# A change to a kernel

A Trainium2 kernel in raw Bass. Each change is traced through the code before it is run; then its result is given, and at the end why.

## The inputs

The reference program's inputs, by name, type and shape:

~~~text
x: float32 [8, 256, 512]
ctx_2048: float32 [8, 256, 512]
L0_attn_Wq: float32 [512, 2048]
L0_attn_Wk: float32 [512, 512]
L0_attn_Wv: float32 [512, 512]
L0_attn_Wo: float32 [2048, 512]
L0_attn_bo: float32 [512]
L0_xattn_ssm_kernel: float32 [32, 512]
L0_xattn_D: float32 [32]
L0_ffn_w_gate_up: float32 [4096, 512]
L0_ffn_w_proj: float32 [512, 2048]
~~~

## The kernel

This version passes the check below. Parts that the changes do not touch are left out, as marked.

~~~python
import itertools
from contextlib import ExitStack
import concourse.bass as bass
import numpy as np
from concourse import mybir
F32 = mybir.dt.float32
F16 = mybir.dt.float16
BF16 = mybir.dt.bfloat16
I32 = mybir.dt.int32
U16 = mybir.dt.uint16
ALU = mybir.AluOpType
ACT = mybir.ActivationFunctionType
# ... lines 13 to 16 left out
B, S, D = 8, 256, 512
TT = S // P
DB = D // P
NH, NG, DH = 32, 8, 64
# ... lines 21 to 23 left out
K_UNITS = KV // (2 * P)
UNITS = K_UNITS + NG
LATE = 3
EARLY = UNITS - LATE
KEY_UNITS = {0: 0, 5: 1}
QUERY_UNITS = {n: g for g, n in enumerate(n for n in range(UNITS) if n not in KEY_UNITS)}
# ... lines 30 to 68 left out
def decoder_layer(nc, x, ctx_pairs, wq, wk, wv, wo, bo, kern, dcoef, w_gu, w_p, rope_cos, rope_sin, key_bias, query_bias,
                  ident, out):
    x2_d = nc.dram_tensor("x2_scratch", (B * S, D), F32).ap()
    halves_d = nc.dram_tensor("unit_halves", (UNITS, 4, HALF, REP, S), F16).ap()
# ... lines 73 to 84 left out
    with ExitStack() as stack:
# ... lines 86 to 90 left out
        bank = stack.enter_context(nc.psum_tensor("bank", [P, 8, 512], F32))
# ... lines 92 to 267 left out
        unit_turned = sem("unit_turned")
# ... lines 269 to 272 left out
        unit_in = [sem(f"unit_in{n}") for n in range(UNITS)]
        v_ready = sem("v_ready")
# ... lines 275 to 288 left out
        pv_free = sem("pv_free")
# ... lines 290 to 309 left out
        y_free = sem("y_free")
        halved = sem("halved")
        mix_done = sem("mix_done")
        ones_done = sem("ones_done")
        first_staged = sem("first_staged")
        first_mixed = sem("first_mixed")
        staged = sem("staged")
        to_filled = sem("to_filled")
        planes_done = sem("planes_done")
        planes_in = sem("planes_in")
        rows_done = sem("rows_done")
        x3_done = sem("x3_done")
        h3_done = sem("h3_done")
        t3_filled = sem("t3_filled")
        h3_hi_done = sem("h3_hi_done")
        h3_lo_done = sem("h3_lo_done")
        h3_in = sem("h3_in")
        up_filled = sem("up_filled")
        silu_done = sem("silu_done")
        hid_done = sem("hid_done")
        square_done = sem("square_done")
        sqsum_done = sem("sqsum_done")
        sqsum_joined = sem("sqsum_joined")
        sum_filled = sem("sum_filled")
        sum_turned = sem("sum_turned")
        rms_turned = sem("rms_turned")
        mean_done = sem("mean_done")
        rms_done = sem("rms_done")
        hn_done = sem("hn_done")
        hn_hi_done = sem("hn_hi_done")
        hn_lo_done = sem("hn_lo_done")
        down_filled = sem("down_filled")
        y_done = sem("y_done")
        out_stored = sem("out_stored")
        N_ROPE = 2
        FIRST_QUANT_STORES, QUANT_STORES = 16 * (1 + FIRST_PT), 16 * (1 + WQT - GUT)
        FIRST_LOADS, LOADS = 16 * (1 + FIRST_PT // PT_OF_BLOCK), 16 * 2
# ... lines 347 to 353 stand in the diff
        FIRST_OUT, FIRST_TURN3, OUT = 0, 2, 6
        TAIL_SUM_AT, TAIL_BOTH = 5, 3 * HB // 4
        PLACED_K, PLACED_Q = 16 * 3, 16 * 2
        QUANT_STEPS = 11
        THRESHOLDS, DIGITS = 4, 8
        TURN = 512
        GU_TURNS = 2 * HID // TURN
# ... lines 361 to 367 stand in the diff
            return PV_BANKS[g % 2]
        STORES = UNITS // 2
        X2_BANKS, X2_EARLY = SC_BANKS, (B - 1) * TT
        X2_LOADS = (range(0, 4), range(4, X2_EARLY))
        X2_BEHIND_OUTPUT = {3: range(0, 3), 5: range(8, 11), 6: range(11, X2_EARLY)}
        X2_BEHIND_VALUES = {6: range(3, 5), 7: range(5, 8)}
        X2_BEHIND_NORMALISE = {4: range(0, 4), 5: range(4, 7), 6: range(7, 9), 7: range(9, X2_EARLY)}
        def x2_bank(n):
            return X2_BANKS[n % 3] if n < X2_EARLY else (PV_BANKS[1], SUM_BANK)[n - X2_EARLY]
        def turned_x2(n):
            heads = slice(n % TT * (HM // TT), (n % TT + 1) * (HM // TT))
            return (bank[:, x2_bank(n), :].rearrange("p (l h r) -> p l h r", l=LB, r=HD), qT[:, :, n // TT, heads, :])
        LAST_X2 = B * TT - 1
        passed = sem("passed")
        def wait_apart(eng, signal, value):
            eng.wait_ge(signal, value)
            eng.sem_inc(passed, 1)
        block = stack.enter_context(nc.Block())
        @block.sync
        def _(sp):
            def load_x(b):
                sp.dma_start(xin[:], x_t[b]).then_inc(xin_in, 16)
            def load_residual(b):
                sp.dma_start(xres[:], x_t[b]).then_inc(xres_in, 16)
            def load_p_block(block, tiles):
                sp.dma_start(wffn[:, tiles, :].rearrange("p a (c d) -> p (a c) d", d=S), p_t[block]).then_inc(wffn_in, 16)
            def load_first_ffn():
                sp.dma_start(wffn[:, 0:WQT - FIRST_PT, :], gu_tiles[:, 0:WQT - FIRST_PT, :]).then_inc(wffn_in, 16)
                for block in range(FIRST_PT // PT_OF_BLOCK):
                    start = WQT - FIRST_PT + PT_OF_BLOCK * block
                    load_p_block(block, slice(start, start + PT_OF_BLOCK))
            def load_ffn(f):
                sp.dma_start(wffn[:, 0:GUT, :], gu_t[f - 1]).then_inc(wffn_in, 16)
                load_p_block(f + 1, slice(GUT, WQT))
            def store_p_tile(block, half, t):
                sp.dma_start(pq_t[block, :, 2 * half:2 * half + 2, :],
                             w_ternary[:, t, :].rearrange("p (c d) -> p c d", d=S)).then_inc(quant_stored, 16)
# ... lines 405 to 434 left out
            sp.dma_start(dcol[:], dcoef.rearrange("(h a) -> h a", a=1)).then_inc(kern_in, 16)
            load_first_ffn()
            sp.wait_ge(t_filled, TT)
            load_x(1)
            def store_unit(b, n):
                sp.wait_ge(unit_lo_done, UNITS * b + n + 1)
                sp.dma_start(halves_d[n].rearrange("c r j s -> (r j) c s"),
                             halves[:, n % 2].rearrange("p v a s -> p (v a) s")).then_inc(unit_stored[n % 2], 16)
            def place(dst, n, heads, components, rows):
                sp.dma_start(dst[rows:rows + len(components) * HALF, heads, :].rearrange("p j s -> p (j s)"),
                             halves_d[n, components.start:components.stop].rearrange("c r j s -> (c r) (j s)")
                             ).then_inc(unit_in[n], 16)
            def place_unit(b, n):
                sp.wait_ge(unit_stored[n % 2], 16 * (STORES * b + n // 2 + 1))
                if n in KEY_UNITS:
                    heads = slice(REP * KEY_UNITS[n], REP * (KEY_UNITS[n] + 1))
                    place(k_high, n, heads, range(0, 2), 0)
                    place(k_high, n, heads, range(0, 2), DH)
                    place(k_low, n, heads, range(2, 4), 0)
                else:
                    heads = slice(REP * QUERY_UNITS[n], REP * (QUERY_UNITS[n] + 1))
                    place(q_both, n, heads, range(0, 4), 0)
                    place(q_high, n, heads, range(0, 2), 0)
            def place_units(b, units):
                for n in units:
                    store_unit(b, n)
                    if n > units[0]:
                        place_unit(b, n - 1)
                place_unit(b, units[-1])
            def place_early(b):
                place_units(b, range(EARLY))
            for n in range(2):
                store_unit(0, n)
            for n in range(2):
                place_unit(0, n)
            for n in range(2, UNITS):
# ... lines 471 to 482 stand in the diff
                        sp.wait_ge(w_lo_done, I_Q[(c + O_SHIFT) // 2] + 1)
                    else:
                        sp.wait_ge(w_rounded, 1)
                    sp.dma_start(wo_raw[c], wo.rearrange("(k p) n -> p k n", p=P)[:, o_rows[c], :]).then_inc(wo_in[c], 16)
            sp.wait_ge(bias_done, Q_PIECES)
            load_residual(0)
            sp.wait_ge(t_filled, 2 * TT)
            load_x(2)
            place_early(1)
            def load_head(h, p):
                src = bass.AP(kpad_d.tensor, h * (P + D) + 1, [[1, P], [1, D]])
                sp.dma_start(toep[:, p, :], src).then_inc(toep_in[p], 16)
                sp.dma_start(cpair[:, p], ctx_pairs[h]).then_inc(toep_in[p], 16)
            def next_residual(b, seen):
                sp.wait_ge(x2_stored, 16 * b)
                sp.wait_ge(ln_step, seen)
                load_residual(b)
            def late_units(b):
                for n in range(EARLY, UNITS):
                    store_unit(b, n)
                    place_unit(b, n)
            def next_share(f):
                sp.wait_ge(quant_stored, QUANT_STORES * (f - 1) + FIRST_QUANT_STORES)
                load_ffn(f)
            def turn_rows(b):
                for i in range(TT):
                    wait_apart(sp, hT_lo_done, TT * b + i + 1)
                    sp.dma_start_transpose(hT_halves[:, :, i * P:(i + 1) * P],
                                           row_halves[:, i].rearrange("p v d -> p (v d)")).then_inc(hT_in, 16)
            def next_inputs(b):
                turn_rows(b + 1)
                next_share(b)
                next_residual(b, 4 * TT * b + 4 * TT)
                load_x(b + 2)
                place_early(b + 1)
            store_x2(0)
            late_units(1)
            store_first_ffn()
            next_inputs(1)
            with sp.Fori(2, B - 2) as b:
                store_x2(b - 1)
                late_units(b)
                store_ffn(b - 1)
                next_inputs(b)
            store_x2(B - 3)
            late_units(B - 2)
            store_ffn(B - 3)
            turn_rows(B - 1)
            next_share(B - 2)
# ... lines 532 to 547 stand in the diff
            store_ffn(SHARES - 1)
            with sp.Fori(0, HM // AHEAD - 1) as n:
                for p in range(AHEAD):
                    sp.wait_ge(y_filled, AHEAD * n + p + 1)
                    load_head(AHEAD * n + p + AHEAD, p)
            def turn_halves(b, p):
                for i in range(TT):
                    wait_apart(sp, h3_lo_done, TT * b + i + 1)
                    sp.dma_start_transpose(h3_halves[p][:, :, i * P:(i + 1) * P],
                                           token_halves[:, i].rearrange("p v d -> p (v d)")).then_inc(h3_in, 16)
            def turn_planes(b):
                for i in range(TT):
                    wait_apart(sp, planes_done, TT * (b - 2) + i + 1)
                    sp.dma_start_transpose(token_planes[:, i].rearrange("p v (l d) -> p (v l) d", d=P),
                                           out_planes[:, i].rearrange("p v l s -> p (v l s)")).then_inc(planes_in, 16)
            def store_rows(b):
                sp.wait_ge(y_done, TT * (b + 1))
                sp.dma_start(out_t[b], x2r[:, bass.ds(TT * b, TT), :]).then_inc(out_stored, 16)
            sp.wait_ge(tern_in, 16 * TURNS)
            turn_planes(2)
            turn_halves(2, 0)
            store_rows(0)
            with sp.Fori(1, B // 2 - 1) as i:
                turn_planes(2 * i + 1)
                turn_halves(2 * i + 1, 1)
                store_rows(2 * i - 1)
                turn_planes(2 * i + 2)
                turn_halves(2 * i + 2, 0)
                store_rows(2 * i)
            turn_planes(B - 1)
            turn_halves(B - 1, 1)
            store_rows(B - 3)
            store_rows(B - 2)
            for i in range(TT):
                sp.wait_ge(y_done, TT * (B - 1) + i + 1)
                sp.dma_start(out_t[B - 1, :, i, :], x2r[:, TT * (B - 1) + i, :]).then_inc(out_stored, 16)
            sp.wait_ge(out_stored, 16 * (B - 1 + TT))
        @block.tensor
        def _(pe):
            def split_product(dst, pairs, first, last):
                n = len(pairs)
                for k, ((lh, ll), (rh, rl)) in enumerate(pairs):
                    pe.matmul(dst, lh, rh, start=first and k == 0, stop=False)
                    pe.matmul(dst, lh, rl, start=False, stop=False)
                    mm = pe.matmul(dst, ll, rh, start=False, stop=last and k == n - 1)
                return mm
            def turn(b, i, to=0):
                pe.wait_ge(ln_done, TT * b + i + 1)
                for k in range(DB):
                    mm = pe.transpose(bank[:, to + i, k * P:(k + 1) * P], xin[:, i, k * P:(k + 1) * P], ident_s[:])
                mm.then_inc(t_filled, 1)
            def feature_tile(dst, col):
                return split_product(dst, [((w_hi[:, k, col:col + P], w_lo[:, k, col:col + P]), (hT_hi[:, k, :], hT_lo[:, k, :]))
                                           for k in range(DB)], True, True)
            def project(b, n, first=False, to=None, between=None):
                if n == 0 and not first and to is None:
                    pe.wait_ge(hT_in, 16 * TT * (b - 1))
                elif n == 0:
                    pe.wait_ge(hT_lo_done, TT * (b + 1))
                elif to is not None and n == 2:
                    pe.wait_ge(unit_turned, UNITS * b + 1)
                elif first and n in (6, 7):
                    pe.wait_ge(v_ready, n - 5)
                elif first and n >= 8:
# ... lines 612 to 621 stand in the diff
                for t in range(2):
                    if t and between is not None:
                        top(between)
                    mm = feature_tile(bank[:, to, t * S:(t + 1) * S], col + t * P)
                mm.then_inc(unit_filled, 1)
            def project_values(b, i, first):
                if not first:
                    pe.wait_ge(wo_undone, TT * (b - 1) + i + 1)
                elif i == 1:
                    pe.wait_ge(unit_turned, 4)
                mm = split_product(bank[:, WO_BANKS[i], :],
                                   [((hT_hi[:, k, i * P:(i + 1) * P], hT_lo[:, k, i * P:(i + 1) * P]),
                                     (w_hi[:, k, NH * DH + KV:], w_lo[:, k, NH * DH + KV:])) for k in range(DB)],
                                   True, True)
                mm.then_inc(v_filled, 1)
            def scores(b, g, first=False):
                if g % REP == 0:
                    pe.wait_ge(unit_in[UNIT_OF_KEYS[g // REP]], PLACED_K * (b + 1))
                pe.wait_ge(unit_in[UNIT_OF_QUERIES[g]], PLACED_Q * (b + 1))
                if g:
                    pe.wait_ge(tanh_done, NG * b + g)
                else:
                    pe.wait_ge(unit_turned, 3 if first else UNITS * b + EARLY)
                if first and g == 0:
                    pe.wait_ge(bias_in, 16)
                if first and g % 2 == 0:
                    pe.wait_ge(bias_done, g // 2 + 1)
                def score_tiles(n):
                    for c in reversed(range(P // KW)):
                        own, keys = slice(c * KW, (c + 1) * KW), slice(n // 2 * P + c * KW, n // 2 * P + (c + 1) * KW)
                        if n < 2:
                            yield (bank[own, SC_BANKS[n], :].rearrange("p (h s) -> p h s", h=2)[:, :, c * KW:], keys,
                                   slice(REP * g + 2 * n, REP * g + 2 * n + 2), slice(c * KW, S))
                        else:
                            yield (bank[own, SC_BANKS[n], :].rearrange("p (h s) -> p h s", h=REP)[:, :, 0:(c + 1) * KW], keys,
                                   slice(REP * g, REP * (g + 1)), slice(P, P + (c + 1) * KW))
                for n in range(3):
                    for dst, keys, heads, queries in score_tiles(n):
                        pe.matmul(dst, k_high[:, g, keys], q_both[:, heads, queries], start=True, stop=False)
                for n in range(3):
                    for dst, keys, heads, queries in score_tiles(n):
                        mm = pe.matmul(dst, k_low[biased, g, keys], q_high[biased, heads, queries], start=False, stop=True)
                mm.then_inc(sc_filled, 1)
            def weigh(dst, n, weights):
                heads = [slice(j * SQ, (j + 1) * SQ) for j in range(REP)]
                for j, own in enumerate(heads):
                    pe.matmul(dst[own], weights(0), sc_first[:, n, j, :], start=True, stop=False)
                for j, own in enumerate(heads):
                    mm = pe.matmul(dst[own, P:S], weights(1), sc_second[:, n, j, :], start=False, stop=True)
                return mm
            def values(b, g, first):
                pe.wait_ge(masked, NG * b + g + 1)
                if g == 0 and first:
                    pe.wait_ge(unit_turned, 6)
# ... lines 676 to 681 stand in the diff
                    mm = weigh(bank[:, pv_bank(g), v * S:(v + 1) * S], g % 3, lambda t: value_half(t, g, v))
                mm.then_inc(pv_filled, 1)
                if first or g not in ADDED:
                    if NG * b + g:
                        pe.wait_ge(rsum_turned, NG * b + g)
                    weigh(bank[:, SUM_BANK, 0:S], g % 3, lambda t: sum_ones[:]).then_inc(sums_filled, 1)
                    return
                pe.wait_ge(keys_added, len(ADDED) * (b - 1) + ADDED.index(g) + 1)
                pe.wait_ge(rsum_turned, NG * b + g)
                for j in range(REP):
                    mm = pe.matmul(bank[j * SQ:(j + 1) * SQ, SUM_BANK, 0:P], sum_ones[:], sc_first[:, g % 3, j, 0:P], start=True, stop=True)
                for j in range(REP):
                    mm = pe.matmul(bank[j * SQ:(j + 1) * SQ, SUM_BANK, P:S], sum_ones[:], key_sum[:, ADDED.index(g) % 2, j, :], start=True, stop=True)
                mm.then_inc(sums_filled, 1)
            def output(b, g):
                pe.wait_ge(ctx_lo_done, NG * b + g + 1)
                for i in range(TT) if g else reversed(range(TT)):
                    if g == 0:
                        pe.wait_ge(unit_turned, UNITS * (b + 1) - i)
                    cols = slice(i * P, (i + 1) * P)
                    mm = split_product(bank[:, WO_BANKS[i], :],
                                       [((ctx_hi[:, c, cols], ctx_lo[:, c, cols]), (wo_hi[g][:, c - 2 * g, :], wo_lo[g][:, c - 2 * g, :]))
                                        for c in (2 * g, 2 * g + 1)], g == 0, g == NG - 1)
                    if g == NG - 1:
                        mm.then_inc(wo_filled, 1)
            def filler(b, step):
                if step < TT:
                    project_values(b, step, False)
                elif step < TT + LATE:
                    project(b, EARLY + step - TT)
                else:
                    output(b, step - WO_AFTER)
            def attend(b):
                for step in range(STEPS):
                    filler(b, step)
                    if step < NG:
                        scores(b, step)
# ... lines 719 to 722 left out
                for n in range(EARLY):
# ... lines 724 to 733 left out
            def last_batch():
                b = B - 1
                for step in range(STEPS):
# ... lines 737 to 739 left out
                    for n in X2_BEHIND_OUTPUT.get(step - WO_AFTER, ()):
# ... lines 741 to 745 left out
                    for n in X2_BEHIND_VALUES.get(step - 2, ()):
                        turn_x2(n)
                for g in range(STEPS - WO_AFTER, NG):
                    output(b, g)
                    for n in X2_BEHIND_OUTPUT.get(g, ()):
# ... lines 751 to 763 left out
            def first_batch():
# ... lines 765 to 791 left out
                for step in range(2, STEPS):
# ... lines 793 to 800 left out
                    if step == 5:
                        pe.wait_ge(unit_turned, UNITS)
                        for i in range(TT):
                            turn(1, i, WO_BANKS[0])
# ... lines 805 to 810 left out
                for n in range(4, EARLY + 1):
                    if 2 * len(AHEAD_BANKS) <= n + 2 < EARLY:
                        project(1, n + 2)
                    if n == 4:
                        pe.wait_ge(unit_turned, UNITS + len(AHEAD_BANKS))
# ... lines 816 to 835 left out
            pe.wait_ge(pv_free, NG * B)
# ... lines 837 to 884 left out
            def up(b, p, n, guarded, turned):
                if n == 0 and turned:
                    pe.wait_ge(h3_in, 16 * TT * (b - 1))
                elif n == 0:
# ... lines 889 to 962 left out
        def _(act):
# ... lines 964 to 967 left out
            def take_values(b, i):
                act.wait_ge(v_filled, TT * b + i + 1)
                act.activation(v_s[:, i, :], bank[:, WO_BANKS[i], :], ACT.Copy, scale=V_DOWN).then_inc(v_ready, 1)
# ... lines 971 to 982 left out
                act.activation(wmax_row[:, len(WO_BY_ROWS):O_PIECES], wmax_piece[:, 0:len(WO_BY_MAX)], ACT.Square).then_inc(wo_row_summed, 1)
            def high_wo(c):
                if c == 0:
                    act.wait_ge(wscale_step, SCALE_STEPS * (I_O + 1))
                    act.wait_ge(wo_in[0], 16)
                if c >= O_SHIFT:
                    act.wait_ge(wo_lo_done, c - O_SHIFT + 1)
                act.activation(wo_hi[c], wo_raw[c], ACT.Copy, scale=wscale[:, I_O:I_O + 1]).then_inc(wo_hi_done, 1)
            def high_ctx(b, g, first):
                act.wait_ge(pv_free, NG * b + g + 1)
                if g == 0 and not first:
                    act.wait_ge(wo_filled, TT * b)
                act.activation(ctx_hi[:, 2 * g:2 * g + 2, :], ctx32[:, g % 2], ACT.Copy).then_inc(ctx_hi_done, 1)
            def high_unit(b, n, first=False):
                act.wait_ge(unit_summed, UNITS * b + n + 1)
                if n >= 2 or not first:
                    act.wait_ge(unit_stored[n % 2], 16 * (STORES * b + n // 2))
                act.copy(halves[:, n % 2, 0], parts[:, n % RING, 0]).then_inc(unit_hi_done, 1)
            def round_share(f):
                act.wait_ge(wffn_in, LOADS * f + FIRST_LOADS)
                act.copy(w_bf[:], wffn[:]).then_inc(w_rounded, 1)
            def spread(f, what, dst, step, tiles):
                act.wait_ge(quant_step, QUANT_STEPS * f + step)
                act.copy(dst[:, tiles].rearrange("p t (n c) -> p t n c", c=GROUP),
                         what[:, tiles].unsqueeze(3).to_broadcast([P, tiles.stop - tiles.start, 512 // GROUP, GROUP])
                         ).then_inc(spread_done, 1)
            def soften(b, g):
                s = sc[:, g % 3]
                act.wait_ge(sc_filled, NG * b + g + 1)
                act.activation(s.rearrange("p (n c) -> p n c", n=3), bank[:, 0:3, :], ACT.Tanh,
                               scale=cap_scale[:, g // 2:g // 2 + 1]).then_inc(tanh_done, 1)
                act.wait_ge(tanh_done, NG * b + g + 1)
                act.activation(s, s, ACT.Exp, scale=CAP).then_inc(exp_done, 1)
            def attend(b):
                for step in range(STEPS):
                    if step == CUT_SLOT:
# ... lines 1019 to 1028 stand in the diff
                            act.activation(row_halves[:, i, 0], xin[:, i, :], ACT.Copy, scale=ACT_SCALE).then_inc(hT_hi_done, 1)
                    if 2 <= step < 2 + LATE:
                        high_unit(b, EARLY + step - 2)
                    if step == NG + 1:
                        round_share(b)
                act.wait_ge(sums_filled, NG * b + LAST_IN_CUT + 1)
                high_ctx(b, NG - 1, False)
                for n in range(EARLY):
                    high_unit(b + 1, n)
                    if 1 <= n < 3:
                        spread(b, gthr, w_cut, THRESHOLDS, HALVES[n - 1])
                    if 3 <= n < 5:
                        spread(b, gscale, w_by, THRESHOLDS, HALVES[n - 3])
            def take_x2(n):
                act.wait_ge(t2_filled, n + 1)
                src, dst = turned_x2(n)
                act.copy(dst[:, :, :, 0:HD], src)
                act.copy(dst[:, :, :, HD:WRAP], src[:, :, :, 0:WRAP - HD]).then_inc(qT_free, 1)
            def last_batch():
                b = B - 1
                for step in range(STEPS):
                    if step == CUT_SLOT:
# ... lines 1051 to 1060 stand in the diff
                        high_unit(b, EARLY + step - 2)
                    for n in X2_BEHIND_VALUES.get(step - 2, ()):
                        take_x2(n)
                high_ctx(b, NG - 1, False)
                for g in range(STEPS - WO_AFTER, NG):
                    for n in X2_BEHIND_OUTPUT.get(g, ()):
                        take_x2(n)
                for n in range(X2_EARLY, LAST_X2):
                    take_x2(n)
            def sum_rows(n):
                raw, hi, _ = WEIGHTS[n]
                act.wait_ge(w_in[n], 16)
                act.activation(hi, raw, ACT.Square, accum_out=wmax[:, n:n + 1]).then_inc(row_summed, 1)
                act.wait_ge(row_summed, n)
                act.activation(square_and_ones(n)[0], ident_s[:], ACT.Copy, scale=wmax[:, n:n + 1]).then_inc(row_squared, 1)
            def first_batch():
                act.wait_ge(ident_in, 16)
                act.activation(first_silu[:], ident_s[:, 0:1], ACT.Square)
                sum_rows(I_Q[0])
                high_weight(I_K)
                for i in range(TT):
                    high(0, i)
                high_weight(I_Q[0])
                sum_rows(I_Q[1])
                sum_rows(I_V)
                high_weight(I_Q[1])
                sum_rows(I_Q[2])
                high_unit(0, 0, True)
                high_weight(I_V)
                act.activation(w_hi[:, :, k_later], wk_raw[:, :, later_keys], ACT.Copy, scale=wscale[:, I_K:I_K + 1]
                               ).then_inc(later_keys_hi_done, 1)
                high_unit(0, 1, True)
                sum_rows(I_Q[3])
                high_unit(0, 2, True)
                round_share(0)
                high_weight(I_Q[2])
                high_unit(0, 3, True)
                take_values(0, 0)
                soften(0, 0)
# ... lines 1100 to 1103 left out
                soften(0, 1)
                high_unit(0, 6, True)
                for step in range(2, STEPS):
                    if step == 5:
                        for i in range(TT):
                            high(1, i, WO_BANKS[0])
                    if step < NG:
                        soften(0, step)
# ... lines 1112 to 1115 left out
                    for c in {7: (6,), 8: (7, 2), 9: (4, 5)}.get(step, ()):
# ... lines 1117 to 1124 left out
                for n in range(len(AHEAD_BANKS), EARLY):
# ... lines 1126 to 1128 left out
                    if n == EARLY - 2:
                        for tiles in HALVES:
                            spread(0, gthr, w_cut, THRESHOLDS, tiles)
                    if n == EARLY - 1:
# ... lines 1133 to 1220 left out
        def _(dve):
# ... lines 1222 to 1240 left out
            def rotate(b, n, first=False, to=None):
# ... lines 1242 to 1245 left out
                dve.wait_ge(unit_filled, UNITS * b + n + 1)
                if n >= RING or not first:
                    dve.wait_ge(unit_lo_done, UNITS * b + n - RING + 1 if n >= RING else UNITS * b)
                dve.tensor_tensor(slot[:, 0], src, cos_s[:].unsqueeze(1).to_broadcast([P, 2, S]), ALU.mult)
                dve.scalar_tensor_tensor(slot[:, 1, 0], src[:, 1], -1.0, sin_s[:], ALU.mult, ALU.mult)
                dve.tensor_tensor(slot[:, 1, 1], src[:, 0], sin_s[:], ALU.mult).then_inc(unit_turned, 1)
            def normalise(b, g, first):
                n = NG * b + g + 1
                if g or not first:
                    dve.wait_ge(pv_free, n - 1)
# ... lines 1256 to 1264 left out
                elif g == 0 and not first:
                    dve.wait_ge(x2_ready, TT * b)
                dve.wait_ge(pv_filled, n)
                dve.tensor_tensor(ctx32[:, g % 2], bank[:, pv_bank(g), :].rearrange("p (v s) -> p v s", v=2),
                                  rsumT.unsqueeze(1).to_broadcast([P, 2, S]), ALU.mult).then_inc(pv_free, 1)
            def output(b, i, dst=None):
# ... lines 1271 to 1274 left out
                dve.scalar_tensor_tensor(scratch, bank[:, WO_BANKS[i], :], undo_o[:], bo_s[:], ALU.mult, ALU.add
# ... lines 1276 to 1355 left out
            def find_above(f):
                dve.wait_ge(spread_done, 4 * f + 2)
                dve.tensor_tensor(w_ternary, w_bf[:], w_cut, ALU.is_gt).then_inc(quant_step, 1)
# ... lines 1359 to 1366 left out
            def scale_digits(f, part):
                base = QUANT_STEPS * f + DIGITS
                dve.wait_ge(quant_step, base + part)
                if part == 0:
                    dve.wait_ge(spread_done, 4 * f + 4)
                    dve.tensor_tensor(w_ternary, w_ternary, w_by, ALU.mult).then_inc(quant_step, 1)
                elif part == 1:
                    dve.tensor_tensor(w_by, w_ternary, w_bf[:], ALU.subtract).then_inc(quant_step, 1)
                else:
                    dve.tensor_tensor(w_ternary, w_bf[:], w_by, ALU.add).then_inc(quant_step, 1)
            def low_unit(b, n):
                dve.wait_ge(unit_hi_done, UNITS * b + n + 1)
                dve.tensor_tensor(halves[:, n % 2, 1], parts[:, n % RING, 0], halves[:, n % 2, 0], ALU.subtract
                                  ).then_inc(unit_lo_done, 1)
            def attend(b):
                for step in range(STEPS):
                    if step == 0:
                        find_below(b - 1)
                    if 2 <= step < 2 + LATE:
                        rotate(b, EARLY + step - 2)
                    if step == 2:
                        scale_digits(b - 1, 0)
                    if step >= 2:
                        normalise(b, step - 2, False)
                    if 2 <= step < 2 + LATE:
                        low_unit(b, EARLY + step - 2)
                    if 4 <= step < 6:
                        scale_digits(b - 1, step - 3)
                    if step == 1:
                        prepare(b + 1, 2 * TT * b)
                    if step == 7:
                        for i in range(TT):
                            statistics_of_x2(i, 2 * TT * b + TT)
                    if step == 6:
                        prepared(b + 1)
                        for i in range(TT):
                            dve.wait_ge(hT_hi_done, TT * (b + 1) + i + 1)
                            dve.scalar_tensor_tensor(row_halves[:, i, 1], xin[:, i, :], ACT_SCALE, row_halves[:, i, 0],
                                                     ALU.mult, ALU.subtract).then_inc(hT_lo_done, 1)
                for n in range(EARLY):
# ... lines 1407 to 1420 stand in the diff
                for part, tiles in enumerate(X2_LOADS):
                    if n == tiles.start:
                        dve.wait_ge(x2r_in[part], 16)
                if n == X2_EARLY:
                    dve.wait_ge(rstd_done, B + 2)
                if n >= 2 * TT:
                    dve.wait_ge(t2_filled, n - 2 * TT + 1)
                dve.tensor_scalar(hbuf[:, n % (2 * TT), :], x2r[:, n, :], ln2_mv[:, n, 0:1], ln2_rstd[:, n:n + 1],
                                  ALU.subtract, ALU.mult).then_inc(h2_done, 1)
            def last_batch():
                b = B - 1
                for step in range(STEPS):
                    if step == 0:
                        find_below(b - 1)
                    if 2 <= step < 2 + LATE:
                        rotate(b, EARLY + step - 2)
                    if step == 2:
                        scale_digits(b - 1, 0)
                    if step >= 2:
                        normalise(b, step - 2, False)
                    if 2 <= step < 2 + LATE:
                        low_unit(b, EARLY + step - 2)
                    if step == 2:
                        for i in range(TT):
                            statistics_of_x2(i, 2 * TT * b)
                    if 4 <= step < 6:
                        scale_digits(b - 1, step - 3)
                    for n in X2_BEHIND_NORMALISE.get(step - 2, ()):
                        standardise_x2(n)
                for i in range(TT):
                    output(b, i, x2r[:, X2_EARLY + i, :])
                for i in range(TT):
                    dve.wait_ge(x2_ready, TT * b + i + 1)
                    n = X2_EARLY + i
                    statistics(x2r[:, n, :], i, (2 * B - 1) * TT + i, ln2_mv[:, n, :])
                for n in range(X2_EARLY, B * TT):
                    standardise_x2(n)
            def first_batch():
                prepare(0, 0)
                dve.wait_ge(ident_in, 16)
                largest(I_K)
                prepared(0)
                find_scale(I_K)
                find_scale(I_Q[0])
                low_weight(I_K)
                for i in range(TT):
                    low(0, i)
                low_weight(I_Q[0])
                find_scale(I_Q[1])
                lay_bias(0)
                dve.wait_ge(rope_in, 16 * N_ROPE)
                rotate(0, 0, True)
                find_scale(I_V)
                low_weight(I_Q[1])
                rotate(0, 1, True)
                low_unit(0, 0)
                rotate(0, 2, True)
                low_unit(0, 1)
                low_later_keys()
                low_weight(I_V)
                low_unit(0, 2)
# ... lines 1482 to 1489 stand in the diff
                low_unit(0, 4)
                dve.memset(kpad[:, 0:P], 0.0).then_inc(kpad_step, 1)
                dve.wait_ge(kern_in, 32)
                dve.tensor_tensor(kpad[:, P:P + 1], kpad[:, P:P + 1], dcol[:], ALU.add).then_inc(kpad_step, 1)
                low_weight(I_Q[3])
                low_unit(0, 5)
                rotate(0, 6, True)
                rotate(0, 7, True)
                low_unit(0, 6)
                for step in range(2, STEPS):
                    if 3 <= step < 5:
                        rotate(0, step + 5, True)
                    if step == 2:
                        prepare(1, TT)
                    if step == 5:
                        for i in range(TT):
                            low(1, i, WO_BANKS[0])
                    if 6 <= step < 6 + len(AHEAD_BANKS):
                        rotate(1, step - 6, to=AHEAD_BANKS[step - 6])
                    if step == STEPS - 1:
                        largest_of_wo(3)
                    normalise(0, step - 2, True)
                    if step < 5:
                        low_unit(0, step + 5)
                    if step < Q_PIECES:
# ... lines 1515 to 1521 stand in the diff
                largest_row_of_wo()
                low_unit(1, STEPS - 8)
                find_scale(I_O)
                dve.wait_ge(wscale_step, SCALE_STEPS * I_O + 3)
                dve.tensor_scalar(undo_o[:], wpow[:, I_V:I_V + 1], wpow[:, I_O:I_O + 1],
                                  1.0 / (ACT_SCALE * W_TOP * W_TOP * V_DOWN), ALU.mult, ALU.mult).then_inc(undo_done, 1)
                for n in range(len(AHEAD_BANKS), EARLY):
                    rotate(1, n)
                    for c in range(2 * n - 3 if n > len(AHEAD_BANKS) else 0, 2 * n - 1):
                        if c < O_PIECES:
                            low_wo(c)
                        if c == O_PIECES - 3:
                            find_thresholds(0)
                    if n > len(AHEAD_BANKS):
                        low_unit(1, n - 1)
                    if n == EARLY - 1:
                        dve.wait_ge(bo_in, 16)
                        for i in range(TT):
                            output(0, i)
                low_unit(1, EARLY - 1)
                find_above(0)
            first_batch()
            with dve.Fori(1, B - 1) as b:
                attend(b)
            last_batch()
            dve.wait_ge(t2_filled, LAST_X2 + 1)
            src, dst = turned_x2(LAST_X2)
            dve.tensor_copy(dst[:, :, :, 0:HD], src)
            dve.tensor_copy(dst[:, :, :, HD:WRAP], src[:, :, :, 0:WRAP - HD]).then_inc(qT_last_free, 1)
            dve.wait_ge(qT_free, LAST_X2)
            dve.wait_ge(qT_last_free, 1)
            dve.sem_inc(mix_done, 1)
            def mix(h, p, first=False):
                dve.wait_ge(y_filled, h + 1)
                mix_behind(h, p, slice(0, LB * B))
                if not first:
# ... lines 1558 to 1713 left out
        def _(pool):
# ... lines 1715 to 1724 left out
            def add_parts(b, n):
                slot = parts[:, n % RING]
                pool.wait_ge(unit_turned, UNITS * b + n + 1)
# ... lines 1728 to 1747 left out
            def attend(b):
                for step in range(STEPS):
# ... lines 1750 to 1753 left out
                    if 2 <= step < 2 + LATE:
                        add_parts(b, EARLY + step - 2)
# ... lines 1756 to 1763 left out
                for n in range(EARLY):
# ... lines 1765 to 1772 left out
            def last_batch():
                b = B - 1
                early, rest = slice(0, X2_EARLY), slice(X2_EARLY, B * TT)
                for step in range(STEPS):
# ... lines 1777 to 1780 left out
                    if 2 <= step < 2 + LATE:
                        add_parts(b, EARLY + step - 2)
                    if step == 5:
                        keep_x2(b - 1, 4 * TT * b + 2 * TT)
                        pool.wait_ge(unit_filled, UNITS * B)
# ... lines 1786 to 1795 left out
            def first_batch():
# ... lines 1797 to 1829 left out
                for n in range(len(AHEAD_BANKS), EARLY):
# ... lines 1831 to 1927 left out
~~~

## The check

Each version is built for the chip and then run in the instruction-level simulator with its race detector on. The run must end, and the outputs must be finite and agree with the reference within bounds. A version can fail by a data race, a semaphore race, a deadlock, NaN or inf, wrong values, a read of memory that it has not written, or a refusal by the build. The simulator fills memory that was never written with NaN and refuses most reads of bytes that still belong to an earlier tile.

## Change 1, to the kernel above

~~~diff
--- before.py
+++ after.py
@@ -347,7 +347,7 @@
         STEPS = NG + 2
         WO_AFTER = 5
         WO_SEEN = 4
-        WO_BEHIND_UNIT = {7: (0,), 8: (1, 6), 9: (7, 2, 4, 5, 3)}
+        WO_BEHIND_UNIT = {8: (0, 1, 6), 9: (7, 2, 4, 5, 3)}
         OUT_AT = HB // 2 - 3
         ROWS_AT = (3, 4)
         FIRST_OUT_AT, FIRST_TURN3_AT = 3, 6
@@ -361,7 +361,7 @@
         TURNS = GU_TURNS + HID // TURN
         SC_BANKS, PV_BANKS, SUM_BANK, WO_BANKS = (0, 1, 2), (3, 6), 7, (4, 5)
         def unit_bank(n):
-            return SC_BANKS[(n + 2) % 3] if n < EARLY else WO_BANKS[(n - EARLY) % 2]
+            return SC_BANKS[(n + 2) % 3] if n < EARLY else (PV_BANKS[1], *WO_BANKS)[n - EARLY]
         FIRST_BANKS = (2, 0, 1, 5, 6, 3, 4, 5, 4, 5)
         AHEAD_BANKS = (4, 5, 4)
         def pv_bank(g):
@@ -471,12 +471,12 @@
                 if n == 7:
                     sp.wait_ge(kpad_step, 2)
                     sp.dma_start(kpad_d, kpad).then_inc(kpad_stored, 16)
-                if n < 6:
+                if n not in (6, UNITS - 1):
                     store_unit(0, n)
-                if 5 <= n < 8:
+                if n == 5:
                     store_unit(0, n + 1)
                 place_unit(0, n)
-                if n == 8:
+                if n == UNITS - 2:
                     store_unit(0, n + 1)
                 for c in WO_BEHIND_UNIT.get(n, ()):
                     if c < O_PIECES - O_SHIFT:
@@ -532,16 +532,15 @@
             next_residual(B - 2, 4 * TT * (B - 1))
             place_early(B - 1)
             store_x2(B - 2)
-            place_units(B - 1, range(EARLY, UNITS - 1))
+            late_units(B - 1)
             sp.wait_ge(x2_stored, 16 * (B - 1))
             def load_x2(n):
                 tiles = slice(X2_LOADS[n].start, X2_LOADS[n].stop)
                 rows = x2_d[tiles.start * P:tiles.stop * P]
                 sp.dma_start(x2r[:, tiles, :], rows.rearrange("(n p) d -> p n d", p=P)).then_inc(x2r_in[n], 16)
             sp.wait_ge(unit_filled, UNITS * B)
-            load_x2(0)
-            place_units(B - 1, range(UNITS - 1, UNITS))
-            load_x2(1)
+            for n in range(2):
+                load_x2(n)
             next_residual(B - 1, 4 * TT * (B - 1) + 2 * TT)
             for h in range(AHEAD):
                 load_head(h, h)
@@ -612,10 +611,10 @@
                     pe.wait_ge(unit_turned, n - 1)
                 elif not first and 3 <= n < EARLY:
                     pe.wait_ge(unit_turned, UNITS * b + n - 2)
-                elif not first and n >= EARLY + TT:
-                    pe.wait_ge(unit_turned, UNITS * b + n - 1)
-                elif not first and n >= EARLY:
-                    pe.wait_ge(v_ready, TT * b + n - EARLY + 1)
+                elif not first and n == EARLY:
+                    pe.wait_ge(pv_free, NG * b)
+                elif not first and n > EARLY:
+                    pe.wait_ge(v_ready, TT * b + n - EARLY)
                 col = NH * DH + 2 * P * KEY_UNITS[n] if n in KEY_UNITS else 2 * P * QUERY_UNITS[n]
                 if to is None:
                     to = FIRST_BANKS[n] if first else unit_bank(n)
@@ -676,6 +675,8 @@
                     pe.wait_ge(wscale_step, SCALE_STEPS * I_Q[3] + 1)
                 if g == 0:
                     pe.wait_ge(v_ready, TT * (b + 1))
+                if g == 1 and not first:
+                    pe.wait_ge(unit_turned, UNITS * b + EARLY + 1)
                 if g >= 2 or not first:
                     pe.wait_ge(pv_free, NG * b + g - 1)
                 for v in range(2):
@@ -1019,10 +1020,10 @@
                         act.wait_ge(quant_step, QUANT_STEPS * (b - 1) + DIGITS)
                     if step >= 3:
                         high_ctx(b, step - 3, False)
+                    if step < NG:
+                        soften(b, step)
                     if step < TT:
                         take_values(b, step)
-                    if step < NG:
-                        soften(b, step)
                     if step == 6:
                         for i in range(TT):
                             act.wait_ge(ln_done, TT * (b + 1) + i + 1)
@@ -1051,10 +1052,10 @@
                         act.wait_ge(quant_step, QUANT_STEPS * (b - 1) + DIGITS)
                     if step >= 3:
                         high_ctx(b, step - 3, False)
+                    if step < NG:
+                        soften(b, step)
                     if step < TT:
                         take_values(b, step)
-                    if step < NG:
-                        soften(b, step)
                     for n in X2_BEHIND_OUTPUT.get(step - WO_AFTER, ()):
                         take_x2(n)
                     if 2 <= step < 2 + LATE:
@@ -1407,14 +1408,17 @@
                     rotate(b + 1, n)
                     if n == 0:
                         find_thresholds(b)
-                    if n:
+                    if n == 4:
+                        find_above(b)
+                    if 0 < n < 4:
                         low_unit(b + 1, n - 1)
-                    if n == 3:
-                        find_above(b)
+                    if n == 5:
+                        low_unit(b + 1, 3)
                     if n == 2:
                         for i in range(TT):
                             output(b, i)
-                low_unit(b + 1, EARLY - 1)
+                for n in range(4, EARLY):
+                    low_unit(b + 1, n)
             def standardise_x2(n):
                 if n == 0:
                     dve.wait_ge(rstd_done, B + 1)
@@ -1482,8 +1486,8 @@
                 find_scale(I_Q[2])
                 rotate(0, 3, True)
                 rotate(0, 4, True)
+                low_unit(0, 3)
                 low_weight(I_Q[2])
-                low_unit(0, 3)
                 find_scale(I_Q[3])
                 lay_bias(1)
                 rotate(0, 5, True)
@@ -1515,7 +1519,7 @@
                         lay_bias(step)
                     if step == 3:
                         prepared(1)
-                    for c in {5: (0,), 7: (1,)}.get(step, ()):
+                    for c in {6: (0,), 7: (1,)}.get(step, ()):
                         largest_of_wo(c)
                     if 7 <= step < STEPS - 1:
                         low_unit(1, step - 7)
~~~

### Trace

1. Hunks in order.
- `WO_BEHIND_UNIT`: wo piece 0 moves from behind unit 7 to behind unit 8.
- `unit_bank`: late units 7, 8, 9 move from banks 4, 5, 4 to 6, 4, 5.
- SP, batch 0: order of `store_unit(0, n)` for units 7 and 8.
- SP, last batch: `late_units` replaces the split stores; both `load_x2` calls follow unit 9.
- `project`: unit 7 waits on `pv_free`, units 8 and 9 on `v_ready`.
- `values`: new `unit_turned` wait for g == 1.
- ACT, `attend` and `last_batch`: `soften` before `take_values`.
- DVE, `attend`: `find_above` and the `low_unit` calls move.
- DVE, first batch: `low_unit(0, 3)` precedes `low_weight(I_Q[2])`; `largest_of_wo(0)` goes from step 5 to 6.

2. SP, batch 0, n = 2 to 9. The new order from n = 5 is: store 5, store 6, place 5; place 6; store 7, place 7; store 8, place 8, store 9; place 9. Each unit is stored once, before its own place. Could store 9 stall the wo loads behind it? It waits `unit_lo_done` 10, which `low_unit(0, step + 5)` gives at DVE step 4, while `largest_of_wo(0)` comes only at step 6. Nothing printed on DVE up to step 4 needs wo piece 0, so this closes.

3. SP, last batch. Store 9 waits `unit_lo_done` 80, from DVE step 4 of `last_batch`. `standardise_x2(0)`, the first printed reader of loaded x2, comes at step 6 (`X2_BEHIND_NORMALISE` key 4). SP can therefore place unit 9 before `load_x2(0)` without a cycle. `unit_filled` >= `UNITS * B` still precedes both loads.

4. Bank 6 for unit 7. PE step 2 of batch b runs `project(b, 7)` after `pv_free >= NG * b`, so every normalise of batch b-1 has read its PV bank, g = 7 in bank 6 included. The next PV writer of bank 6 is `values(b, 1)`, since `PV_BANKS[g % 2]` gives 6 for odd g. It waits `unit_turned >= UNITS * b + 8`, and the eighth increment is rotate 7. For b = 1 these are `pv_free` 8 and `unit_turned` 18; for b = 7 they are 56 and 78. DVE rotates unit 7 at step 2 ahead of `normalise(b, 0)`, and its project was issued before `values(b, 1)`. There is no race and no cycle at bank 6.

5. Banks 4 and 5 for units 8 and 9, on entry. `project_values(b, 0)` fills bank 4 and `project_values(b, 1)` bank 5. Unit 8 waits `v_ready` >= 2b+1 and writes bank 4; unit 9 waits 2b+2 and writes bank 5. Each wait covers the `take_values` of its own bank. Entry closes.

6. Moving `take_values` behind `soften`: `soften(b, 0)` needs `scores(b, 0)`, which PE issues at step 0 without any `v_ready` wait. `soften(b, 1)` likewise follows step 1 scores. The first PE waits on `v_ready` are `values(b, 0)` and `project(b, 8)`, after both scores. No cycle.

7. Banks 4 and 5, on exit. Who writes them next? PE step 5 is `filler(b, 5)`, hence `output(b, 0)`. Its lines are unchanged: `for i in range(TT) if g else reversed(range(TT))`, with `pe.wait_ge(unit_turned, UNITS * (b + 1) - i)` and destination `bank[:, WO_BANKS[i], :]`.
- i = 1 goes first: it waits 10b+9 and writes bank 5.
- i = 0 follows: it waits 10b+10 and writes bank 4.
The count 10b+9 says units 0 to 8 are turned. In the old map unit 8 sat in bank 5 and unit 9 in bank 4, so both waits matched. In the new map unit 9 sits in bank 5, and 10b+9 does not say that `rotate(b, 9)` has read it.

8. Numbers for b = 1: `project(1, 9)` at PE step 4 fills bank 5 and makes `unit_filled` 20. DVE `rotate(1, 9)` reads bank 5 in three instructions, and only the last makes `unit_turned` 20. `output(1, 0)`, i = 1, may start its `start=True` matmul into bank 5 at count 19, which rotate 8 gave at DVE step 3. The i = 0 wait for 20 comes after those matmuls.

9. Does another wait between these PE instructions supply the order? After project 9 come `scores(b, 4)`, which waits `unit_in` of units 5 and 6 and `tanh_done` 8b+4, and `values(b, 2)`, which waits `masked` 8b+3, `pv_free` 8b+1 and `rsum_turned` 8b+2. `pv_free` 8b+1 is `normalise(b, 0)` at DVE step 2, two steps before rotate 9. The units placed are early ones. None of these requires unit 9 by the printed lines.

10. `output` also waits `ctx_lo_done` >= 8b+1. Its value hangs on `high_ctx(b, 0)` at ACT step 3, which needs only `normalise(b, 0)`. The lines that increment `ctx_lo_done` are left out, as is the placing of that work against `add_parts(b, 9)` on pool at step 4. Only if it stood behind that call would it imply rotate 9. The printed data dependence does not.

11. What the overlap means: the Trainium skill's PSUM page says a TensorE write and a VectorE read on one bank and quadrant at once raise a collision, so even different columns of the bank do not help. Here the output matmul covers all 512 columns and unit 9 fills both halves of 256, so the bytes themselves overlap too.

12. Could batch 0 hide the same pattern? `FIRST_BANKS[9]` is also 5, but PE step 5 there waits `unit_turned` `UNITS` before `turn(1, i, WO_BANKS[0])`. That is a full wait of 10, so batch 0 is covered at that point.

13. DVE tail of `attend`. The new order is rotate 3, low 2; rotate 4, `find_above`; rotate 5, low 3; rotate 6; low 4, 5, 6. `rotate(b, n)` waits `unit_lo_done` for n - RING. RING is left out. With 3, rotate 5 needs low 2 and rotate 6 needs low 3, both already issued; with 2, rotate 5 would block itself. Nothing printed gives a RING of 2, so no fault is claimed. `find_above` waits `spread_done` 4b+2, produced behind high 1 and high 2 on ACT, which do not need low 3. High 5 needs store 3, hence low 3, which DVE reaches without high 5.

14. `low_unit(0, 3)` before `low_weight(I_Q[2])`: it waits `unit_hi_done` 4. ACT reaches `high_unit(0, 3, True)` after `high_weight(I_Q[2])`, whose scale comes from `find_scale(I_Q[2])`, already issued on DVE. Rotate 3 is issued too. This closes.

15. Weighing: the one fault found is `output(b, 0)`, i = 1, overwriting bank 5 while `rotate(b, 9)` may still read it, first at b = 1. The waits fit the old bank map and were not moved with it. The doubt left is an order hidden in the unseen producer of `ctx_lo_done`; the RING size is a lesser one. The forecast is a data race on PSUM bank 5.

Verdict before the run: it fails with a data race (chance of passing: 21 in 100).

### Result

The version failed with a data race.

~~~text
PsumBankConflict: PSUM bank conflict (core 0): PE WRITE(bank) and the earlier DVE READ(bank) both use PSUM bank 5, partitions 0-31, and nothing orders them: the earlier instruction is DVE instruction #224 and engine PE is only synchronized with DVE instructions through #217.
Prior Instruction I-11273 : DVE TensorTensor out=[dt.float32@parts_set+768:[[3072, 128], [1, 256]]] in=[dt.float32@bank_set+2560:[[4096, 128], [1, 256]], dt.float32@sin_s_set:[[256, 128], [1, 256]]] op=AluOpType.mult  update:S[unit_turned]++1
Current Instruction I-2115 :  PE Matmult wait:S[unit_turned]>=19 out=[dt.float32@bank_set+2560:[[4096, 128], [1, 512]]] in=[dt.float16@region_o_set:[[16384, 128], [1, 512]], dt.float16@ctx_hi_set+128:[[4096, 128], [1, 128]]] start_tensor_calc=True stop_tensor_calc=False tile_size=(128, 128) tile_position=(0, 0) 
~~~

## Trying a fix

Step 7 found this: PE's `unit_turned` >= 19 is `output(1, 0)`, i = 1; DVE #224 is the third instruction of `rotate(1, 9)`, still reading bank 5. The repair tried here starts with bank 4 at 10b+9 and gives bank 5 the full 10b+10.

~~~diff
--- before.py
+++ after.py
@@ -697,7 +697,7 @@
             def output(b, g):
                 pe.wait_ge(ctx_lo_done, NG * b + g + 1)
-                for i in range(TT) if g else reversed(range(TT)):
+                for i in range(TT):
                     if g == 0:
-                        pe.wait_ge(unit_turned, UNITS * (b + 1) - i)
+                        pe.wait_ge(unit_turned, UNITS * (b + 1) - TT + i + 1)
                     cols = slice(i * P, (i + 1) * P)
                     mm = split_product(bank[:, WO_BANKS[i], :],
~~~

For b = 1, i = 0 waits 19 and overwrites unit 8 in bank 4; i = 1 waits 20 and overwrites unit 9 in bank 5. The larger count was already awaited before leaving the loop, so no new cycle arises. Batch 0 likely rests on its printed `unit_turned` wait for 13. The risk left is a second fault hidden by the first, in the moved stores, loads or low units. Chance of passing: 86 in 100.

The patched version passed the check.

The run confirms that each bank now waits for its own unit, and that no second fault shows in the check; it was not run on a chip. The patch cures the fault and gives up no printed part of the change. Keeping the reversed order with `UNITS * (b + 1)` for both banks would also cure it, but would hold bank 4 for unit 9 as well. That batch 0 rests on the wait for 13 remains a guess at left-out lines.

## Why change 1 failed

The deciding rule is ordering, from the code: a wait on a count covers only the reads that were finished when that count was given. Before the change, unit 8 sat in bank 5 and unit 9 in bank 4, so the reversed order of `output(b, 0)` matched the order of the turns. By the Trainium skill's PSUM page an overlap here would raise a collision on a chip.

The trace in hindsight. Steps 7 and 8 decided it and hold, and the patched version passes with the two banks taken in the order of their units. One detail of step 10 is false: it says that `high_ctx(b, 0)` needs only `normalise(b, 0)`, but with g == 0 and not first it also waits `wo_filled` >= `TT * b`. That count names the outputs of batch b-1, so it orders nothing behind `rotate(b, 9)`, and the verdict stands.

Step 10 left open whether the unseen producer of `ctx_lo_done` carried an order behind `rotate(b, 9)`, which was the main doubt under the verdict. The message closes that: PE was synchronized with DVE only through #217. Step 13 left RING open. The message's `parts_set` row is 3072 elements, and one slot is 2 × 2 × 256 = 1024, so RING is 3, and rotates 5 and 6 need low 2 and low 3, both already issued.

To carry over. When a change permutes which PSUM bank each unit uses, recheck every later writer of those banks whose wait is a count such as `UNITS * (b + 1) - i`, since the count names a unit by order and not by bank. Check both the entry wait and the exit wait of each bank.
